# Sizes of the short closing chunks in the node phases of a three-phase GNN kernel

A Trainium2 kernel in raw Bass, reviewed for correctness before it was run.

## The reference

~~~python
import numpy as np
import jax
import jax.numpy as jnp
def _softmax(x, axis=-1):
    return jax.nn.softmax(x, axis=axis)
def _gelu(x):
    return jax.nn.gelu(x, approximate=True)
def _silu(x):
    return jax.nn.silu(x)
def _sigmoid(x):
    return jax.nn.sigmoid(x)
def _layernorm(x, axis=-1, eps=1e-05):
    m = jnp.mean(x, axis=axis, keepdims=True)
    v = jnp.var(x, axis=axis, keepdims=True)
    return (x - m) / jnp.sqrt(v + eps)
def _scatter_add(tgt, idx, src, axis=0):
    return tgt.at[idx].add(src)
def _segment_sum(src, seg, n):
    return jax.ops.segment_sum(src, seg, n)
kernel_name = 'mk_gnn_resnorm_d2_gnn_r8_27842c'
def setup_inputs(seed: int=0):
    np.random.seed(seed)
    _w = jnp.asarray
    def _rec_inputs():
        import jax
        import jax.numpy as jnp
        _gk = jax.random.key(seed)
        x = -0.0001006 + 1 * jax.random.normal(jax.random.fold_in(_gk, 1), (12500, 96), jnp.float32)
        src = jax.random.randint(jax.random.fold_in(_gk, 2), (200000,), 0, 12500, jnp.int32)
        dst = jax.random.randint(jax.random.fold_in(_gk, 3), (200000,), 0, 12500, jnp.int32)
        _o = jnp.argsort(dst, stable=True)
        src = src[_o]
        dst = dst[_o]
        edge_attr_17 = jax.random.uniform(jax.random.fold_in(_gk, 12), (200000, 17), jnp.float32, 0.0, 1)
        return (x, src, dst, edge_attr_17)
    x, src, dst, edge_attr_17 = _rec_inputs()
    def _L0_gnn_setup():
        import jax, jax.numpy as jnp
        import numpy as np
        N = 6250
        E = 100000
        D = 96
        ED = 17
        key = jax.random.key(seed)
        ks = jax.random.split(key, 12)
        x = jax.random.normal(ks[0], (N, D), dtype=jnp.float32)
        edge_index = jax.random.randint(ks[1], (2, E), 0, N, dtype=jnp.int64)
        edge_attr = jax.random.uniform(ks[2], (E, ED), dtype=jnp.float32)
        s = 1.0 / np.sqrt(ED)
        W1 = jax.random.uniform(ks[3], (D, ED), jnp.float32, -s, s)
        b1 = jax.random.uniform(ks[4], (D,), jnp.float32, -s, s)
        s = 1.0 / np.sqrt(D)
        W2 = jax.random.uniform(ks[5], (D, D), jnp.float32, -s, s)
        b2 = jax.random.uniform(ks[6], (D,), jnp.float32, -s, s)
        Ws = jax.random.uniform(ks[7], (D, D), jnp.float32, -s, s)
        bs = jax.random.uniform(ks[8], (D,), jnp.float32, -s, s)
        Wn = jax.random.uniform(ks[9], (D, D), jnp.float32, -s, s)
        bn = jax.random.uniform(ks[10], (D,), jnp.float32, -s, s)
        return {'x': x, 'edge_index': edge_index, 'edge_attr': edge_attr, 'W1': W1, 'b1': b1, 'W2': W2, 'b2': b2, 'Ws': Ws, 'bs': bs, 'Wn': Wn, 'bn': bn}
    _L0_gnn_all = _L0_gnn_setup()
    _L0_gnn_in = {k: v for k, v in _L0_gnn_all.items() if k in ('W1', 'b1', 'W2', 'b2', 'Ws', 'bs', 'Wn', 'bn')}
    del _L0_gnn_all
    def _L1_gnn_setup():
        import jax, jax.numpy as jnp
        import numpy as np
        N_NODES = 6250
        N_EDGES = 100000
        D_IN = 96
        D_HID = 96
        D_OUT = 96
        EPS = 1e-12
        def _sage_pool_layer(x, src, dst, Wp, bp, Ws, Wn, b, n_nodes):
            m = jax.nn.relu(x @ Wp + bp)
            msgs = m[src]
            agg = jax.ops.segment_max(msgs, dst, num_segments=n_nodes)
            agg = jnp.where(jnp.isfinite(agg), agg, 0.0)
            return x @ Ws + agg @ Wn + b
        def _l2norm(h):
            n = jnp.linalg.norm(h, axis=1, keepdims=True)
            return h / jnp.maximum(n, EPS)
        key = jax.random.key(seed)
        ks = jax.random.split(key, 16)
        x = jax.random.normal(ks[0], (N_NODES, D_IN), dtype=jnp.float32)
        src = jax.random.randint(ks[1], (N_EDGES,), 0, N_NODES)
        dst = jax.random.randint(ks[2], (N_EDGES,), 0, N_NODES)
        s = 1.0 / np.sqrt(D_IN)
        return {'x': x, 'src': src, 'dst': dst, 'Wp1': jax.random.normal(ks[3], (D_IN, D_IN), dtype=jnp.float32) * s, 'bp1': jnp.zeros((D_IN,), jnp.float32), 'Ws1': jax.random.normal(ks[4], (D_IN, D_HID), dtype=jnp.float32) * s, 'Wn1': jax.random.normal(ks[5], (D_IN, D_HID), dtype=jnp.float32) * s, 'b1': jnp.zeros((D_HID,), jnp.float32), 'Wp2': jax.random.normal(ks[6], (D_HID, D_HID), dtype=jnp.float32) * s, 'bp2': jnp.zeros((D_HID,), jnp.float32), 'Ws2': jax.random.normal(ks[7], (D_HID, D_OUT), dtype=jnp.float32) * s, 'Wn2': jax.random.normal(ks[8], (D_HID, D_OUT), dtype=jnp.float32) * s, 'b2': jnp.zeros((D_OUT,), jnp.float32)}
    _L1_gnn_all = _L1_gnn_setup()
    _L1_gnn_in = {k: v for k, v in _L1_gnn_all.items() if k in ('Wp1', 'bp1', 'Ws1', 'Wn1', 'b1', 'Wp2', 'bp2', 'Ws2', 'Wn2', 'b2')}
    del _L1_gnn_all
    return {'x': x, 'src': src, 'dst': dst, 'edge_attr_17': edge_attr_17, 'L0_gnn_W1': _L0_gnn_in['W1'], 'L0_gnn_b1': _L0_gnn_in['b1'], 'L0_gnn_W2': _L0_gnn_in['W2'], 'L0_gnn_b2': _L0_gnn_in['b2'], 'L0_gnn_Ws': _L0_gnn_in['Ws'], 'L0_gnn_bs': _L0_gnn_in['bs'], 'L0_gnn_Wn': _L0_gnn_in['Wn'], 'L0_gnn_bn': _L0_gnn_in['bn'], 'L1_gnn_Wp1': _L1_gnn_in['Wp1'], 'L1_gnn_bp1': _L1_gnn_in['bp1'], 'L1_gnn_Ws1': _L1_gnn_in['Ws1'], 'L1_gnn_Wn1': _L1_gnn_in['Wn1'], 'L1_gnn_b1': _L1_gnn_in['b1'], 'L1_gnn_Wp2': _L1_gnn_in['Wp2'], 'L1_gnn_bp2': _L1_gnn_in['bp2'], 'L1_gnn_Ws2': _L1_gnn_in['Ws2'], 'L1_gnn_Wn2': _L1_gnn_in['Wn2'], 'L1_gnn_b2': _L1_gnn_in['b2']}
def reference(x, src, dst, edge_attr_17, L0_gnn_W1, L0_gnn_b1, L0_gnn_W2, L0_gnn_b2, L0_gnn_Ws, L0_gnn_bs, L0_gnn_Wn, L0_gnn_bn, L1_gnn_Wp1, L1_gnn_bp1, L1_gnn_Ws1, L1_gnn_Wn1, L1_gnn_b1, L1_gnn_Wp2, L1_gnn_bp2, L1_gnn_Ws2, L1_gnn_Wn2, L1_gnn_b2):
    import jax
    import jax.numpy as jnp
    def _L0_gnn_ref(x, edge_index, edge_attr, W1, b1, W2, b2, Ws, bs, Wn, bn):
        import jax, jax.numpy as jnp
        import numpy as np
        N = 6250
        E = 100000
        D = 96
        ED = 17
        src, dst = (edge_index[0], edge_index[1])
        h = jax.nn.relu(edge_attr @ W1.T + b1)
        w = h @ W2.T + b2
        msg = w * x[src]
        agg = jax.ops.segment_sum(msg, dst, num_segments=x.shape[0])
        return jax.nn.relu(x @ Ws.T + bs + agg @ Wn.T + bn)
    def _L1_gnn_ref(x, src, dst, Wp1, bp1, Ws1, Wn1, b1, Wp2, bp2, Ws2, Wn2, b2):
        import jax, jax.numpy as jnp
        import numpy as np
        N_NODES = 6250
        N_EDGES = 100000
        D_IN = 96
        D_HID = 96
        D_OUT = 96
        EPS = 1e-12
        def _sage_pool_layer(x, src, dst, Wp, bp, Ws, Wn, b, n_nodes):
            m = jax.nn.relu(x @ Wp + bp)
            msgs = m[src]
            agg = jax.ops.segment_max(msgs, dst, num_segments=n_nodes)
            agg = jnp.where(jnp.isfinite(agg), agg, 0.0)
            return x @ Ws + agg @ Wn + b
        def _l2norm(h):
            n = jnp.linalg.norm(h, axis=1, keepdims=True)
            return h / jnp.maximum(n, EPS)
        n = x.shape[0]
        h = _sage_pool_layer(x, src, dst, Wp1, bp1, Ws1, Wn1, b1, n)
        h = jax.nn.relu(h)
        h = _l2norm(h)
        h = _sage_pool_layer(h, src, dst, Wp2, bp2, Ws2, Wn2, b2, n)
        h = _l2norm(h)
        return h
    edge_index = jnp.stack([src, dst])
    x = _layernorm(x + _L0_gnn_ref(x, edge_index, edge_attr_17, L0_gnn_W1, L0_gnn_b1, L0_gnn_W2, L0_gnn_b2, L0_gnn_Ws, L0_gnn_bs, L0_gnn_Wn, L0_gnn_bn), axis=-1)
    x = _layernorm(x + _L1_gnn_ref(x, src, dst, L1_gnn_Wp1, L1_gnn_bp1, L1_gnn_Ws1, L1_gnn_Wn1, L1_gnn_b1, L1_gnn_Wp2, L1_gnn_bp2, L1_gnn_Ws2, L1_gnn_Wn2, L1_gnn_b2), axis=-1)
    return x
_drawn_inputs = setup_inputs
def setup_inputs(seed=0):
    import zlib
    import numpy as np
    out = dict(_drawn_inputs(seed))
    spreads = {'L1_gnn_bp1': (0.0, 0.1),
     'L1_gnn_b1': (0.0, 0.1),
     'L1_gnn_bp2': (0.0, 0.1),
     'L1_gnn_b2': (0.0, 0.1)}
    factors = {}
    for name, (base, spread) in spreads.items():
        noise = np.random.default_rng([zlib.crc32(name.encode()), seed]).standard_normal(out[name].shape)
        drawn = base * np.exp(spread * noise) if base else spread * noise
        out[name] = jnp.asarray(drawn.astype(out[name].dtype))
    for name, factor in factors.items():
        out[name] = (out[name] * factor).astype(out[name].dtype)
    return out
~~~

## The kernel before

This version passed the check below.

~~~python
from contextlib import ExitStack
import numpy as np
import concourse.bass as bass
from concourse import mybir
ALU = mybir.AluOpType
ACT = mybir.ActivationFunctionType
AX = mybir.AxisListType
F32 = mybir.dt.float32
BF16 = mybir.dt.bfloat16
I32 = mybir.dt.int32
P = 128
N, E, D, ED = 12500, 200000, 96, 17
T = -(-E // P)
EP = P * T
G = 28
NB = -(-T // G)
GL = T - (NB - 1) * G
assert NB % 2 == 0
GQ = 4
NG = G // GQ
assert NG * ED <= P
HALF = 20
assert HALF % GQ == 0 and HALF < GL
NBLK = -(-N // P)
NP = NBLK * P
C = 7
SHORT = [7, 3, 3, 1]
SIZES = [C] * ((NBLK - sum(SHORT)) // C) + SHORT
NC = len(SIZES)
assert sum(SIZES) == NBLK and NC % 2 == 0
PEEL = len(SHORT) // 2 + 1
ZROW = EP
TURNS = NB // 2
CS = 4
assert CS * TURNS >= NBLK
D1 = D + 1
LN_EPS = 1e-5
L2_EPS = 1e-12
def parts(steps):
    return [(0, HALF), (HALF, steps)]
def steps_of(b):
    return GL if among_last(b, NB, 1) else G
def among_last(j, n, k):
    return isinstance(j, int) and j >= n - k
def size(j):
    return SIZES[j] if isinstance(j, int) else C
def start(j):
    return sum(SIZES[:j]) if isinstance(j, int) else j * C
def gathered_blocks(i, s, j):
    return sum(SIZES[s:j:2]) if isinstance(j, int) else i * C
def build(nc, src, dst, ea, x_rows, x_pm, xT, w1z, b1, w2a, wsa, wn, wpsa, out):
    with ExitStack() as ctx:
        def sb(name, shape, dt=F32):
            return ctx.enter_context(nc.sbuf_tensor(name, shape, dt))
        def sem(name):
            return ctx.enter_context(nc.semaphore(name))
        def sem2(name):
            return [sem(f"{name}{s}") for s in range(2)]
        states = nc.dram_tensor("states", (EP + 1, D), F32).ap()
        states_v = states[0:EP, :].rearrange("(p t) d -> p (t d)", p=P)
        m_tab = [nc.dram_tensor(f"m_tab{i}", (NP, D), F32).ap() for i in range(2)]
        m_tab_v = [m.rearrange("(k p) d -> p k d", p=P) for m in m_tab]
        self_tab = [nc.dram_tensor(f"self_tab{i}", (P, (TURNS * CS if i == 0 else NBLK) * D), F32).ap()
                    for i in range(3)]
        x1_tab = nc.dram_tensor("x1_tab", (P, NBLK * D), F32).ap()
        src_idx = sb("src_idx", [P, 2, G], I32)
        ring = sb("ring", [P, 2, G, D])
        run = sb("run", [P, 2, G, D])
        dst_i = sb("dst_i", [P, T], I32)
        dst_hi_i = sb("dst_hi_i", [P, T], I32)
        dst_lo_i = sb("dst_lo_i", [P, T], I32)
        dst_hi = sb("dst_hi", [P, T], BF16)
        dst_lo = sb("dst_lo", [P, T], BF16)
        keep = sb("keep", [P, T])
        keep_b = sb("keep_b", [P, 2, G])
        zeros_w = sb("zeros_w", [P, P], BF16)
        iota_i = sb("iota_i", [P, P], I32)
        iota = sb("iota", [P, P], BF16)
        hot_hi = sb("hot_hi", [P, G, NBLK], BF16)
        hot_lo = sb("hot_lo", [P, G, P], BF16)
        ea_sb = sb("ea_sb", [NG * ED, 2, GQ * P])
        hT = sb("hT", [D1, 2, GQ * P])
        w1z_sb = sb("w1z_sb", [NG * ED, NG, D])
        b1_sb = sb("b1_sb", [D, 1])
        w2a_sb = sb("w2a_sb", [D1, D])
        ident = sb("ident", [P, P])
        upper = sb("upper", [P, P])
        ones = sb("ones", [P, P])
        ends_f = sb("ends_f", [P, 2])
        ends_b = sb("ends_b", [P, 2, D])
        last_row = sb("last_row", [D, P])
        whole_row = sb("whole_row", [D, P])
        cont_row = sb("cont_row", [D, P])
        pass_row = sb("pass_row", [D, P])
        same_first = sb("same_first", [P, T])
        head_n = sb("head_n", [P, 1])
        head_base_i = sb("head_base_i", [P, 1], I32)
        head_base = sb("head_base", [P, 1])
        head_idx = sb("head_idx", [P, 1], I32)
        carry = sb("carry", [D, P + 1])
        carry_in = sb("carry_in", [D, P])
        head_rows = sb("head_rows", [P, D])
        head_fixed = sb("head_fixed", [P, D])
        hist = sb("hist", [P, NBLK])
        nodes_cum = sb("nodes_cum", [P, NBLK])
        end_a = sb("end_a", [P, NBLK])
        end_b = sb("end_b", [P, NBLK])
        some = sb("some", [P, NBLK])
        end_idx = sb("end_idx", [P, NBLK + 2 * C], I32)
        end_slot = sb("end_slot", [P, 2, C], I32)
        agg = sb("agg", [P, 2, C, D])
        aggT = sb("aggT", [D, 2, C * P])
        self_in = sb("self_in", [P, 2, C, D])
        res_in = sb("res_in", [P, 2, C, D])
        t1 = sb("t1", [P, C, D])
        t2 = sb("t2", [P, C, D])
        sq = sb("sq", [P, C, D])
        stat = sb("stat", [P, 3, C])
        bn = sb("bn", [P, C, 6])
        mean_var = sb("mean_var", [P, C, 2])
        scratch = sb("scratch", [P, 2])
        node_new = sb("node_new", [P, 2, C, D])
        nodeT = sb("nodeT", [D1, 2, C * P])
        xT_sb = sb("xT_sb", [D + 2, CS * P])
        pre_sb = sb("pre_sb", [P, CS, D])
        m_sb = sb("m_sb", [P, 2, C, D])
        self_out = sb("self_out", [P, 2, C, D])
        wsa_sb = sb("wsa_sb", [D + 2, D])
        wn_sb = sb("wn_sb", [D, 3, D])
        wpsa_sb = sb("wpsa_sb", [D1, 2, 2 * D])
        eps_col = sb("eps_col", [P, 1])
        zero_col = sb("zero_col", [P, 1])
        zrow = sb("zrow", [1, D])
        ps = [ctx.enter_context(nc.psum_tensor(f"ps{i}", [P, 512], F32)) for i in range(8)]
        ps_h, ps_w, ps_hist, ps_pre = ps[0:2], ps[2:4], ps[4], ps[6]
        ps_t, ps_o, ps_ms = ps[0:2], ps[2:4], ps[4:8]
        s_credit = sem("s_credit")
        idx_loaded = sem2("idx_loaded")
        dst_loaded, weights_loaded = sem("dst_loaded"), sem("weights_loaded")
        ea_loaded, xT_loaded = sem2("ea_loaded"), sem("xT_loaded")
        gathered = [[sem2(f"gathered{ph}_{s}_") for s in range(2)] for ph in range(3)]
        turn_begun = sem("turn_begun")
        step_done = sem("step_done")
        run_stored = [sem2(f"run_stored{s}_") for s in range(2)]
        h_ready, h_copied, w_ready, msg_done = sem("h_ready"), sem("h_copied"), sem("w_ready"), sem("msg_done")
        hot_ready, hist_added = sem("hot_ready"), sem("hist_added")
        consts_made, prep = sem("consts_made"), sem("prep")
        keep_copied = sem("keep_copied")
        ends_ready, rows_ready = sem("ends_ready"), sem("rows_ready")
        tables_ready = sem("tables_ready")
        last_T, carried, carry_ready, carry_back = sem("last_T"), sem("carried"), sem("carry_ready"), sem("carry_back")
        head_got, head_ready, head_put = sem("head_got"), sem("head_ready"), sem("head_put")
        hist_copied, hist_summed, end_step, end_ready = sem("hist_copied"), sem("hist_summed"), sem("end_step"), sem("end_ready")
        agg_gathered = sem2("agg_gathered")
        aggT_ready, aggT_copied = sem("aggT_ready"), sem("aggT_copied")
        o_ready, o_used = sem("o_ready"), sem("o_used")
        node_step, node_ready = sem("node_step"), sem("node_ready")
        var_in, std_ready = sem("var_in"), sem("std_ready")
        nodeT_ready, nodeT_copied = sem("nodeT_ready"), sem("nodeT_copied")
        ms_ready, m_copied, self_copied = sem("ms_ready"), sem("m_copied"), sem("self_copied")
        node_in, m_stored, self_stored, new_stored = sem2("node_in"), sem2("m_stored"), sem2("self_stored"), sem2("new_stored")
        pre_ready, pre_copied, pre_stored = sem("pre_ready"), sem("pre_copied"), sem("pre_stored")
        zero_ready, zero_stored = sem("zero_ready"), sem("zero_stored")
        block = ctx.enter_context(nc.Block())
        def in_pairs(eng, n, body, peel):
            with eng.Fori(0, n // 2 - peel) as i:
                for s in range(2):
                    body(i, s, i * 2 + s)
            for i in range(n // 2 - peel, n // 2):
                for s in range(2):
                    body(i, s, i * 2 + s)
        def flat(ap):
            return ap.rearrange("p c d -> p (c d)")
        @block.sync
        def _(sp):
            sp.sem_inc(step_done, 2 * G + 1)
            sp.sem_inc(h_copied, 2)
            sp.sem_inc(w_ready, 2)
            sp.sem_inc(msg_done, 2)
            sp.sem_inc(hist_added, 1)
            sp.sem_inc(pre_copied, 1)
            sp.sem_inc(pre_stored, 16)
            sp.sem_inc(nodeT_copied, 2)
            sp.sem_inc(aggT_copied, 2)
            sp.sem_inc(o_used, 1)
            sp.sem_inc(m_copied, 1)
            sp.sem_inc(self_copied, 1)
            for s in range(2):
                for h in range(2):
                    sp.sem_inc(run_stored[s][h], 16)
                sp.sem_inc(m_stored[s], 16)
                sp.sem_inc(self_stored[s], 16)
                sp.sem_inc(new_stored[s], 16)
            for s in range(2):
                sp.dma_start(src_idx[:, s, :], src[:, s * G:(s + 1) * G]).then_inc(idx_loaded[s], 16)
            sp.dma_start(dst_i[:, :], dst).then_inc(dst_loaded, 16)
            weights = [(wsa_sb[:, :], wsa), (w1z_sb[:, :, :], w1z), (b1_sb[:, :], b1), (w2a_sb[:, :], w2a),
                       (wn_sb[:, :, :], wn), (wpsa_sb[:, :, :], wpsa)]
            for to, of in weights:
                sp.dma_start(to, of).then_inc(weights_loaded, 16)
            for s in range(2):
                sp.dma_start(ea_sb[:, s, :], ea[:, s, :]).then_inc(ea_loaded[s], 16)
            sp.dma_start(xT_sb[0:D, :], xT[:, 0:CS * P]).then_inc(xT_loaded, 16)
            sp.wait_ge(zero_ready, 1)
            sp.dma_start(states[ZROW:ZROW + 1, :], zrow[:, :]).then_inc(zero_stored, 16)
            for ph in range(3):
                def edge(i, s, b):
                    load = not among_last(b, NB, 2)
                    if load:
                        for h, (g0, g1) in enumerate(parts(G)):
                            sp.wait_ge(gathered[ph][s][h], i * (16 * (g1 - g0)) + 16 * (g1 - g0))
                        sp.dma_start(src_idx[:, s, :], src[:, bass.ds((b + 2) * G, G)]).then_inc(idx_loaded[s], 16)
                    for h, (g0, g1) in enumerate(parts(steps_of(b))):
                        sp.wait_ge(step_done, b * G + (ph * T + 2 * G + 1 + g1))
                        if load and ph == 0 and h == 1:
                            sp.wait_ge(w_ready, b * NG + NG + 2)
                            sp.dma_start(ea_sb[:, s, :], ea[:, bass.ds(b + 2, 1), :].rearrange("a b c -> a (b c)")
                                         ).then_inc(ea_loaded[s], 16)
                        sp.dma_start(states_v[:, bass.ds(b * (G * D) + g0 * D, (g1 - g0) * D)],
                                     flat(run[:, s, g0:g1])).then_inc(run_stored[s][h], 16)
                    if ph == 0 and s == 0:
                        sp.wait_ge(pre_copied, i + 2)
                        sp.dma_start(self_tab[0][:, bass.ds(i * (CS * D), CS * D)], flat(pre_sb[:, :, :])).then_inc(pre_stored, 16)
                        if load:
                            sp.dma_start(xT_sb[0:D, :], xT[:, bass.ds((i + 1) * (CS * P), CS * P)]).then_inc(xT_loaded, 16)
                in_pairs(sp, NB, edge, 1)
                if ph < 2:
                    for s in range(2):
                        for h, (g0, g1) in enumerate(parts(G)):
                            short = G - GL if s == 1 and h == 1 else 0
                            sp.wait_ge(gathered[ph][s][h], 16 * ((g1 - g0) * TURNS - short))
                        sp.dma_start(src_idx[:, s, :], src[:, s * G:(s + 1) * G]).then_inc(idx_loaded[s], 16)
                def load_nodes(s, j):
                    n, cols = size(j), bass.ds(start(j) * D, size(j) * D)
                    sp.dma_start(flat(self_in[:, s, 0:n]), self_tab[ph][:, cols]).then_inc(node_in[s], 16)
                    if ph != 1:
                        x_in = x_pm if ph == 0 else x1_tab
                        sp.dma_start(flat(res_in[:, s, 0:n]), x_in[:, cols]).then_inc(node_in[s], 16)
                def node(i, s, j):
                    n, cols = size(j), bass.ds(start(j) * D, size(j) * D)
                    sp.wait_ge(node_ready, j + (ph * NC + 1))
                    if not among_last(j, NC, 2):
                        load_nodes(s, j + 2)
                    if ph != 1:
                        x_out = x1_tab if ph == 0 else out
                        sp.dma_start(x_out[:, cols], flat(node_new[:, s, 0:n])).then_inc(new_stored[s], 16)
                    if ph < 2:
                        sp.wait_ge(m_copied, j + (ph * NC + 2))
                        sp.dma_start(m_tab_v[ph][:, bass.ds(start(j), n), :], m_sb[:, s, 0:n]).then_inc(m_stored[s], 16)
                        sp.wait_ge(self_copied, j + (ph * NC + 2))
                        sp.dma_start(self_tab[ph + 1][:, cols], flat(self_out[:, s, 0:n])).then_inc(self_stored[s], 16)
                half = 16 * (NC // 2)
                if ph == 0:
                    sp.wait_ge(pre_stored, 16 * TURNS + 16)
                for s in range(2):
                    if ph:
                        sp.wait_ge(self_stored[s], half * ph + 16)
                    if ph == 2:
                        sp.wait_ge(new_stored[s], half + 16)
                for s in range(2):
                    load_nodes(s, s)
                in_pairs(sp, NC, node, PEEL)
            for s in range(2):
                sp.wait_ge(new_stored[s], half * 2 + 16)
        @block.gpsimd
        def _(pool):
            pool.memset(ones[:, :], 1.0).then_inc(prep, 1)
            pool.iota(iota_i[:, :], [[1, P]], base=0, channel_multiplier=0)
            pool.iota(head_base_i[:, :], [[1, 1]], base=-1, channel_multiplier=T)
            pool.wait_ge(prep, 1)
            pool.affine_select(out=ident[:, :], in_=ones[:, :], compare_op=ALU.is_equal, fill=0.0, base=0,
                               pattern=[[-1, P]], channel_multiplier=1)
            pool.affine_select(out=upper[:, :], in_=ones[:, :], compare_op=ALU.is_ge, fill=0.0, base=0,
                               pattern=[[1, P]], channel_multiplier=-1).then_inc(consts_made, 1)
            for ph in range(3):
                table = x_rows if ph == 0 else m_tab[ph - 1]
                if ph:
                    for s in range(2):
                        pool.wait_ge(m_stored[s], 16 * (NC // 2) * ph + 16)
                def gather(i, s, b):
                    pool.wait_ge(idx_loaded[s], i * 16 + (ph * 16 * (NB // 2) + 16))
                    pool.wait_ge(step_done, b * G + (ph * T + G + 1))
                    pool.sem_inc(turn_begun, 1)
                    for g in range(steps_of(b)):
                        pool.indirect_dma_start(ring[:, s, g, :], None, table,
                                                bass.IndirectOffsetOnAxis(src_idx[:, s, g:g + 1], 0)
                                                ).then_inc(gathered[ph][s][g >= HALF], 16)
                in_pairs(pool, NB, gather, 1)
                for s in range(2):
                    for h in range(2):
                        pool.wait_ge(run_stored[s][h], 16 * TURNS * (ph + 1) + 16)
                pool.wait_ge(tables_ready, 1)
                pool.wait_ge(zero_stored, 16)
                pool.indirect_dma_start(head_rows[:, :], None, states,
                                        bass.IndirectOffsetOnAxis(head_idx[:, 0:1], 0)).then_inc(head_got, 16)
                pool.wait_ge(head_ready, ph + 1)
                pool.indirect_dma_start(states, bass.IndirectOffsetOnAxis(head_idx[:, 0:1], 0),
                                        head_fixed[:, :], None).then_inc(head_put, 16)
                pool.wait_ge(head_put, 16 * (ph + 1))
                def node_gather(i, s, j):
                    pool.wait_ge(end_ready, j + (ph * NC + 1))
                    pool.wait_ge(aggT_copied, j + (ph * NC + 1))
                    pool.sem_inc(turn_begun, 1)
                    for c in range(size(j)):
                        pool.indirect_dma_start(agg[:, s, c, :], None, states,
                                                bass.IndirectOffsetOnAxis(end_slot[:, s, c:c + 1], 0)
                                                ).then_inc(agg_gathered[s], 16)
                in_pairs(pool, NC, node_gather, PEEL)
        @block.tensor
        def _(pe):
            pe.wait_ge(weights_loaded, 16 * 6)
            pe.wait_ge(tables_ready, 2)
            pe.wait_ge(consts_made, 1)
            pe.wait_ge(ends_ready, 1)
            for n in range(2):
                mm = nc.tensor.matmul(ps_ms[1][0:D, n * P:(n + 1) * P], ends_b[:, n, :], ident[:, :], start=True, stop=True)
            mm.then_inc(rows_ready, 1)
            def hidden(i, s, b, g):
                bank = (s * NG + g) % 2
                pe.wait_ge(h_copied, b * NG + (g + 1))
                nc.tensor.matmul(ps_h[bank][0:D, :], w1z_sb[:, g, :], ea_sb[:, s, :], start=True, stop=True
                                 ).then_inc(h_ready, 1)
            def weight(i, s, b, g):
                bank = (s * NG + g) % 2
                pe.wait_ge(h_copied, b * NG + (g + 3))
                pe.wait_ge(msg_done, b * NG + (g + 1))
                for q in range(GQ):
                    mm = nc.tensor.matmul(ps_w[bank][:, q * D:(q + 1) * D], hT[:, bank, q * P:(q + 1) * P],
                                          w2a_sb[:, :], start=True, stop=True)
                mm.then_inc(w_ready, 1)
            def edge(i, s, b):
                pe.wait_ge(ea_loaded[s], i * 16 + 16)
                groups = -(-steps_of(b) // GQ)
                hidden(i, s, b, 0)
                for g in range(1, groups):
                    hidden(i, s, b, g)
                    weight(i, s, b, g - 1)
                weight(i, s, b, groups - 1)
                pe.wait_ge(hot_ready, b + 1)
                for g in range(steps_of(b)):
                    mm = nc.tensor.matmul(ps_hist[:, 0:NBLK], hot_lo[:, g, :], hot_hi[:, g, :],
                                          start=False, stop=False, skip_group_check=True)
                mm.then_inc(hist_added, 1)
                if s == 0:
                    pe.wait_ge(xT_loaded, i * 16 + 16)
                    pe.wait_ge(pre_copied, i + 1)
                    for c in range(CS):
                        mm = nc.tensor.matmul(ps_pre[:, c * D:(c + 1) * D], xT_sb[:, c * P:(c + 1) * P], wsa_sb[:, :],
                                              start=True, stop=True)
                    mm.then_inc(pre_ready, 1)
            nc.tensor.matmul(ps_hist[:, 0:NBLK], zeros_w[:, :], zeros_w[:, 0:NBLK], start=True, stop=False, skip_group_check=True)
            in_pairs(pe, NB, edge, 1)
            pe.wait_ge(hist_copied, 1)
            nc.tensor.matmul(ps_ms[1][:, 0:NBLK], upper[:, :], hist[:, :], start=True, stop=True)
            nc.tensor.matmul(ps_ms[1][:, P:P + NBLK], ones[:, :], hist[:, :], start=True, stop=True).then_inc(hist_summed, 1)
            for ph in range(3):
                pe.wait_ge(step_done, (ph + 1) * T + 2 * G + 1)
                pe.transpose(ps_t[0][0:D, 0:P], run[:, 1, GL - 1, :], ident[:, :]).then_inc(last_T, 1)
                pe.wait_ge(carry_ready, ph + 1)
                pe.transpose(ps_t[1][:, 0:D], carry_in[:, :], ident[0:D, 0:D]).then_inc(carry_back, 1)
                pe.wait_ge(head_ready, ph + 1)
                def agg_transposes(i, s, j):
                    n = size(j)
                    pe.wait_ge(agg_gathered[s], gathered_blocks(i, s, j) * 16 + (ph * sum(SIZES[s::2]) + n) * 16)
                    if ph < 2:
                        pe.wait_ge(nodeT_copied, j + (ph * NC + 1))
                    for c in range(n):
                        mm = pe.transpose(ps_t[c // 4][0:D, (c % 4) * P:(c % 4 + 1) * P], agg[:, s, c, :], ident[:, :])
                    mm.then_inc(aggT_ready, 1)
                def agg_products(i, s, j):
                    pe.wait_ge(aggT_copied, j + (ph * NC + 3))
                    pe.wait_ge(o_used, j + (ph * NC + 1))
                    for c in range(size(j)):
                        mm = nc.tensor.matmul(ps_o[c // 4][:, (c % 4) * D:(c % 4 + 1) * D], aggT[:, s, c * P:(c + 1) * P],
                                              wn_sb[:, ph, :], start=True, stop=True)
                    mm.then_inc(o_ready, 1)
                def node_transposes(i, s, j):
                    pe.wait_ge(node_ready, j + (ph * NC + 1))
                    for c in range(size(j)):
                        mm = pe.transpose(ps_t[c // 4][0:D, (c % 4) * P:(c % 4 + 1) * P], node_new[:, s, c, :], ident[:, :])
                    mm.then_inc(nodeT_ready, 1)
                def node_products(i, s, j):
                    pe.wait_ge(nodeT_copied, j + (ph * NC + 3))
                    pe.wait_ge(m_copied, j + (ph * NC + 1))
                    pe.wait_ge(self_copied, j + (ph * NC + 1))
                    for c in range(size(j)):
                        mm = nc.tensor.matmul(ps_ms[c // 2][:, (c % 2) * 2 * D:(c % 2 + 1) * 2 * D],
                                              nodeT[:, s, c * P:(c + 1) * P], wpsa_sb[:, ph, :], start=True, stop=True)
                    mm.then_inc(ms_ready, 1)
                def both(i, s, j):
                    ahead = not among_last(j, NC, 2)
                    node_transposes(i, s, j)
                    if ahead:
                        agg_transposes(i + 1, s, j + 2)
                    node_products(i, s, j)
                    if ahead:
                        agg_products(i + 1, s, j + 2)
                def agg_only(i, s, j):
                    agg_transposes(i, s, j)
                    agg_products(i, s, j)
                if ph < 2:
                    for s in range(2):
                        agg_only(0, s, s)
                    in_pairs(pe, NC, both, PEEL)
                else:
                    in_pairs(pe, NC, agg_only, PEEL)
        @block.scalar
        def _(act):
            act.wait_ge(weights_loaded, 16 * 6)
            act.wait_ge(tables_ready, 2)
            def edge(i, s, b):
                for g in range(-(-steps_of(b) // GQ)):
                    bank = (s * NG + g) % 2
                    act.wait_ge(h_ready, b * NG + (g + 1))
                    act.wait_ge(w_ready, b * NG + (g + 1))
                    nc.scalar.activation(hT[0:D, bank, :], ps_h[bank][0:D, :], ACT.Relu, bias=b1_sb[:, 0:1]
                                         ).then_inc(h_copied, 1)
                if s == 0:
                    act.wait_ge(pre_ready, i + 1)
                    act.wait_ge(pre_stored, i * 16 + 16)
                    nc.scalar.activation(flat(pre_sb[:, :, :]), ps_pre[:, 0:CS * D], ACT.Copy).then_inc(pre_copied, 1)
            in_pairs(act, NB, edge, 1)
            for ph in range(3):
                def root(count, j, eps):
                    n = size(j)
                    of = mean_var[:, 0:n, 1] if eps is eps_col else stat[:, 0, 0:n]
                    act.wait_ge(var_in, count)
                    nc.scalar.activation(stat[:, 1, 0:n], of, ACT.Sqrt, bias=eps[:, 0:1]).then_inc(std_ready, 1)
                def copy_blocks(to, n):
                    for c0 in range(0, n, 4):
                        c1 = min(n, c0 + 4)
                        last = nc.scalar.activation(to[:, c0 * P:c1 * P], ps_t[c0 // 4][0:D, 0:(c1 - c0) * P], ACT.Copy)
                    return last
                def copy_agg(i, s, j):
                    act.wait_ge(aggT_ready, j + (ph * NC + 1))
                    copy_blocks(aggT[:, s, :], size(j)).then_inc(aggT_copied, 1)
                    if not among_last(j, NC, 2):
                        nc.scalar.activation(end_slot[:, s, :], end_idx[:, bass.ds(start(j + 2), C)], ACT.Copy
                                             ).then_inc(end_ready, 1)
                def copy_nodes(i, s, j):
                    act.wait_ge(nodeT_ready, j + (ph * NC + 1))
                    copy_blocks(nodeT[0:D, s, :], size(j)).then_inc(nodeT_copied, 1)
                def copy_products(i, s, j):
                    act.wait_ge(ms_ready, j + (ph * NC + 1))
                    act.wait_ge(m_stored[s], i * 16 + (ph * 16 * (NC // 2) + 16))
                    n = size(j)
                    banks = range(-(-n // 2))
                    ms = [ps_ms[q][:, 0:min(2, n - 2 * q) * 2 * D].rearrange("p (w d) -> p w d", d=2 * D) for q in banks]
                    for q in banks:
                        last = nc.scalar.activation(m_sb[:, s, 2 * q:min(2 * q + 2, n), :], ms[q][:, :, 0:D],
                                                    ACT.Relu, bias=zero_col[:, 0:1])
                    last.then_inc(m_copied, 1)
                    act.wait_ge(self_stored[s], i * 16 + (ph * 16 * (NC // 2) + 16))
                    for q in banks:
                        last = nc.scalar.activation(self_out[:, s, 2 * q:min(2 * q + 2, n), :], ms[q][:, :, D:2 * D], ACT.Copy)
                    last.then_inc(self_copied, 1)
                if ph < 2:
                    eps = eps_col if ph == 0 else zero_col
                    def both(i, s, j):
                        copy_nodes(i, s, j)
                        if not among_last(j, NC, 2):
                            copy_agg(i + 1, s, j + 2)
                        if not among_last(j, NC, 1):
                            root(j + (ph * NC + 2), j + 1, eps)
                        copy_products(i, s, j)
                    copy_agg(0, 0, 0)
                    copy_agg(0, 1, 1)
                    root(ph * NC + 1, 0, eps)
                    in_pairs(act, NC, both, PEEL)
                else:
                    def roots(i, s, j):
                        if not among_last(j, NC, 1):
                            copy_agg(i + s, 1 - s, j + 1)
                        root(j * 2 + (2 * NC + 1), j, zero_col)
                        root(j * 2 + (2 * NC + 2), j, eps_col)
                    copy_agg(0, 0, 0)
                    in_pairs(act, NC, roots, PEEL)
        @block.vector
        def _(dve):
            done = [0]
            def chain(ins):
                done[0] += 1
                ins.then_inc(end_step, 1)
                dve.wait_ge(end_step, done[0])
            v = nc.vector
            chain(v.memset(run[:, 1, G - 1, :], 0.0))
            v.memset(zrow[:, :], 0.0).then_inc(zero_ready, 1)
            v.memset(zeros_w[:, :], 0.0)
            v.memset(eps_col[:, :], LN_EPS)
            v.memset(zero_col[:, :], 0.0)
            v.memset(nodeT[D:D1, :, :], 1.0)
            v.memset(xT_sb[D:D + 2, :], 1.0)
            v.memset(carry[:, 0:1], 0.0)
            v.memset(cont_row[:, 0:1], 0.0)
            v.memset(keep[:, 0:1], 0.0)
            v.memset(end_idx[:, NBLK:], 0)
            v.memset(hT[D:D1, :, :], 1.0)
            v.memset(head_rows[:, 0:1], 0.0).then_inc(tables_ready, 2)
            dve.wait_ge(dst_loaded, 16)
            dve.wait_ge(consts_made, 1)
            v.tensor_copy(ends_f[:, 0:1], dst_i[:, 0:1])
            chain(v.tensor_copy(ends_f[:, 1:2], dst_i[:, T - 1:T]))
            v.tensor_scalar(ends_b[:, 0, :], ones[:, 0:D], ends_f[:, 0:1], None, ALU.mult)
            v.tensor_scalar(ends_b[:, 1, :], ones[:, 0:D], ends_f[:, 1:2], None, ALU.mult).then_inc(ends_ready, 1)
            v.tensor_tensor(keep[:, 1:T], dst_i[:, 1:T], dst_i[:, 0:T - 1], ALU.is_equal)
            v.tensor_scalar(dst_hi_i[:, :], dst_i[:, :], 7, None, ALU.arith_shift_right)
            chain(v.tensor_scalar(dst_lo_i[:, :], dst_i[:, :], P - 1, None, ALU.bitwise_and))
            v.tensor_copy(dst_hi[:, :], dst_hi_i[:, :])
            v.tensor_copy(dst_lo[:, :], dst_lo_i[:, :])
            v.tensor_copy(head_base[:, :], head_base_i[:, :])
            v.tensor_copy(iota[:, :], iota_i[:, :])
            chain(v.tensor_scalar(same_first[:, :], dst_i[:, :], ends_f[:, 0:1], None, ALU.is_equal))
            chain(v.tensor_reduce(head_n[:, :], same_first[:, :], AX.X, ALU.add))
            v.tensor_tensor(head_idx[:, :], head_n[:, :], head_base[:, :], ALU.add)
            dve.wait_ge(rows_ready, 1)
            chain(v.tensor_copy(last_row[:, :], ps_ms[1][0:D, P:2 * P]))
            v.tensor_tensor(cont_row[:, 1:P], ps_ms[1][0:D, 1:P], last_row[:, 0:P - 1], ALU.is_equal)
            chain(v.tensor_tensor(whole_row[:, :], ps_ms[1][0:D, 0:P], last_row[:, :], ALU.is_equal))
            chain(v.tensor_tensor(pass_row[:, :], whole_row[:, :], cont_row[:, :], ALU.mult))
            for ph in range(3):
                merge = ALU.add if ph == 0 else ALU.max
                def edge(i, s, b):
                    steps = steps_of(b)
                    dve.wait_ge(step_done, b * G + (ph * T + G + 1))
                    v.tensor_scalar(keep_b[:, s, 0:steps], keep[:, bass.ds(b * G, steps)], 0.0, None, ALU.add).then_inc(keep_copied, 1)
                    if ph == 0:
                        dve.wait_ge(hist_added, b + 1)
                        v.tensor_tensor(hot_hi[:, 0:steps, :], iota[:, 0:NBLK].unsqueeze(1).to_broadcast([P, steps, NBLK]),
                                        dst_hi[:, bass.ds(b * G, steps)].unsqueeze(2).to_broadcast([P, steps, NBLK]),
                                        ALU.is_equal)
                        v.tensor_tensor(hot_lo[:, 0:steps, :], iota[:, :].unsqueeze(1).to_broadcast([P, steps, P]),
                                        dst_lo[:, bass.ds(b * G, steps)].unsqueeze(2).to_broadcast([P, steps, P]), ALU.is_equal
                                        ).then_inc(hot_ready, 1)
                    dve.wait_ge(keep_copied, b + (ph * NB + 1))
                    for g in range(steps):
                        for h, (g0, g1) in enumerate(parts(steps)):
                            if g == g0:
                                full = parts(G)[h][1] - g0
                                dve.wait_ge(gathered[ph][s][h], i * (16 * full) + 16 * (g1 - g0))
                                dve.wait_ge(run_stored[s][h], i * 16 + (ph * 16 * TURNS + 16))
                        if ph == 0 and g % GQ == 0:
                            n, g_end = g // GQ, min(g + GQ, steps)
                            dve.wait_ge(w_ready, b * NG + (n + 3))
                            v.tensor_tensor(flat(ring[:, s, g:g_end]), ps_w[(s * NG + n) % 2][:, 0:(g_end - g) * D],
                                            flat(ring[:, s, g:g_end]), ALU.mult).then_inc(msg_done, 1)
                            dve.wait_ge(msg_done, b * NG + (n + 3))
                        before = run[:, s, g - 1, :] if g else run[:, 1 - s, G - 1, :]
                        dve.wait_ge(step_done, b * G + (ph * T + 2 * G + 1 + g))
                        v.scalar_tensor_tensor(run[:, s, g, :], before, keep_b[:, s, g:g + 1], ring[:, s, g, :],
                                               ALU.mult, merge).then_inc(step_done, 1)
                in_pairs(dve, NB, edge, 1)
                if ph == 0:
                    dve.wait_ge(hist_added, NB + 1)
                    v.tensor_copy(hist[:, :], ps_hist[:, 0:NBLK]).then_inc(hist_copied, 1)
                dve.wait_ge(last_T, ph + 1)
                v.tensor_tensor_scan(carry[:, 1:P + 1], pass_row[:, :], ps_t[0][0:D, 0:P], 0.0, ALU.mult, merge
                                     ).then_inc(carried, 1)
                dve.wait_ge(carried, ph + 1)
                v.tensor_tensor(carry_in[:, :], cont_row[:, :], carry[:, 0:P], ALU.mult).then_inc(carry_ready, 1)
                if ph == 0:
                    dve.wait_ge(hist_summed, 1)
                    chain(v.tensor_tensor_scan(nodes_cum[:, :], ones[:, 0:NBLK], ps_ms[1][:, P:P + NBLK], 0.0, ALU.mult, ALU.add))
                    chain(v.tensor_tensor(end_a[:, :], nodes_cum[:, :], ps_ms[1][:, P:P + NBLK], ALU.subtract))
                    chain(v.tensor_tensor(end_b[:, :], ps_ms[1][:, 0:NBLK], end_a[:, :], ALU.add))
                    v.tensor_scalar(end_a[:, :], end_b[:, :], -float(ZROW + 1), None, ALU.add)
                    chain(v.tensor_scalar(some[:, :], hist[:, :], 0.0, None, ALU.is_gt))
                    chain(v.tensor_tensor(end_b[:, :], end_a[:, :], some[:, :], ALU.mult))
                    chain(v.tensor_scalar(end_idx[:, 0:NBLK], end_b[:, :], float(ZROW), None, ALU.add))
                for s in range(2):
                    v.tensor_copy(end_slot[:, s, :], end_idx[:, s * C:(s + 1) * C]).then_inc(end_ready, 1)
                dve.wait_ge(head_got, 16 * (ph + 1))
                dve.wait_ge(carry_back, ph + 1)
                v.tensor_tensor(head_fixed[:, :], ps_t[1][:, 0:D], head_rows[:, :], merge).then_inc(head_ready, 1)
                n_in = 32 if ph != 1 else 16
                base_in = [0, 32 * (NC // 2), 48 * (NC // 2)][ph]
                n_steps = [4, 5, 7][ph]
                base_steps = [0, 4 * NC, 9 * NC][ph]
                def node(i, s, j):
                    at, n = [0], size(j)
                    def link(ins):
                        at[0] += 1
                        ins.then_inc(node_step, 1)
                        dve.wait_ge(node_step, j * n_steps + (base_steps + at[0]))
                    def wide(k):
                        return stat[:, k, 0:n].unsqueeze(2).to_broadcast([P, n, D])
                    def layer_norm(out_ap, count):
                        for c in range(n):
                            last = v.bn_stats(bn[:, c, :], t1[:, c, :])
                        link(last)
                        v.memset(scratch[:, 1:2], 0.0)
                        for c in range(n):
                            last = v.bn_aggr(mean_var[:, c, :], bn[:, c, :])
                        last.then_inc(var_in, 1)
                        dve.wait_ge(std_ready, count)
                        link(v.reciprocal(stat[:, 2, 0:n], stat[:, 1, 0:n]))
                        for c in range(n):
                            last = v.tensor_scalar(out_ap[:, c, :], t1[:, c, :], mean_var[:, c, 0:1], stat[:, 2, c:c + 1],
                                                   ALU.subtract, ALU.mult)
                        last.then_inc(node_ready, 1)
                    def l2_scale(count):
                        link(v.tensor_tensor(sq[:, 0:n, :], t2[:, 0:n, :], t2[:, 0:n, :], ALU.mult))
                        v.tensor_reduce(stat[:, 0, 0:n], sq[:, 0:n, :], AX.X, ALU.add).then_inc(var_in, 1)
                        dve.wait_ge(std_ready, count)
                        link(v.tensor_scalar(stat[:, 0, 0:n], stat[:, 1, 0:n], L2_EPS, None, ALU.max))
                        link(v.reciprocal(stat[:, 2, 0:n], stat[:, 0, 0:n]))
                    dve.wait_ge(o_ready, j + (ph * NC + 1))
                    dve.wait_ge(node_in[s], i * n_in + (base_in + n_in))
                    before = t2 if ph == 2 else t1
                    for c0 in range(0, n, 4):
                        c1 = min(n, c0 + 4)
                        last = v.tensor_tensor(flat(before[:, c0:c1]), ps_o[c0 // 4][:, 0:(c1 - c0) * D],
                                               flat(self_in[:, s, c0:c1]), ALU.add)
                    link(last)
                    v.memset(scratch[:, 0:1], 0.0).then_inc(o_used, 1)
                    if ph == 0:
                        link(v.scalar_tensor_tensor(t1[:, 0:n, :], t1[:, 0:n, :], 0.0, res_in[:, s, 0:n], ALU.max, ALU.add))
                        dve.wait_ge(new_stored[s], i * 16 + 16)
                        layer_norm(node_new[:, s], j + 1)
                    elif ph == 1:
                        link(v.tensor_scalar(t2[:, 0:n, :], t1[:, 0:n, :], 0.0, None, ALU.max))
                        l2_scale(j + (NC + 1))
                        v.tensor_tensor(node_new[:, s, 0:n], t2[:, 0:n, :], wide(2), ALU.mult).then_inc(node_ready, 1)
                    else:
                        l2_scale(j * 2 + (2 * NC + 1))
                        for c in range(n):
                            last = v.scalar_tensor_tensor(t1[:, c, :], t2[:, c, :], stat[:, 2, c:c + 1], res_in[:, s, c, :],
                                                          ALU.mult, ALU.add)
                        link(last)
                        dve.wait_ge(new_stored[s], i * 16 + (16 * (NC // 2) + 16))
                        layer_norm(node_new[:, s], j * 2 + (2 * NC + 2))
                    assert at[0] == n_steps
                    dve.wait_ge(node_ready, j + (ph * NC + 1))
                in_pairs(dve, NC, node, PEEL)
def kernel(**inputs):
    from concourse import bacc
    from concourse.bass_utils import run_bass_kernel_spmd
    a = {k: np.asarray(v) for k, v in inputs.items()}
    f32, i32 = np.float32, np.int32
    def rows(x, n, fill=0):
        pad = np.full((n - x.shape[0],) + x.shape[1:], fill, x.dtype)
        return np.concatenate([x, pad])
    def steps(x):
        x = x.reshape((P, T) + x.shape[1:])
        return np.concatenate([x, np.zeros((P, NB * G - T) + x.shape[2:], x.dtype)], 1)
    src = steps(rows(a["src"], EP))
    dst = rows(a["dst"], EP, NP).reshape(P, T)
    ea = steps(rows(a["edge_attr_17"], EP)).reshape(P, NB, NG, GQ, ED).transpose(2, 4, 1, 3, 0).reshape(NG * ED, NB, GQ * P)
    x = rows(a["x"], NP)
    x_pm = x.reshape(NBLK, P, D).transpose(1, 0, 2).reshape(P, NBLK * D)
    w1z = np.zeros((NG * ED, NG, D), f32)
    for g in range(NG):
        w1z[g * ED:(g + 1) * ED, g] = a["L0_gnn_W1"].T
    w2a = np.concatenate([a["L0_gnn_W2"].T, a["L0_gnn_b2"][None]])
    wsa = np.concatenate([a["L0_gnn_Ws"].T, a["L0_gnn_bs"][None], a["L0_gnn_bn"][None]])
    wn = np.stack([a["L0_gnn_Wn"].T, a["L1_gnn_Wn1"], a["L1_gnn_Wn2"]], 1)
    wpsa = np.stack([np.concatenate([np.concatenate([a[f"L1_gnn_Wp{n}"], a[f"L1_gnn_bp{n}"][None]]),
                                     np.concatenate([a[f"L1_gnn_Ws{n}"], a[f"L1_gnn_b{n}"][None]])], 1) for n in (1, 2)], 1)
    arrays = {"src": src, "dst": dst, "ea": ea, "x_pm": x_pm, "xT": rows(x, TURNS * CS * P).T, "w1z": w1z,
              "b1": a["L0_gnn_b1"][:, None], "w2a": w2a, "wsa": wsa, "wn": wn, "wpsa": wpsa, "x_rows": x}
    arrays = {k: np.ascontiguousarray(v) for k, v in arrays.items()}
    nc = bacc.Bacc("TRN2", target_bir_lowering=False, num_devices=1)
    aps = {k: nc.dram_tensor(k, v.shape, mybir.dt.from_np(v.dtype), kind="ExternalInput").ap() for k, v in arrays.items()}
    out = nc.dram_tensor("out", (P, NBLK * D), F32, kind="ExternalOutput").ap()
    build(nc, **aps, out=out)
    r = run_bass_kernel_spmd(nc, [arrays], core_ids=[0])
    got = np.asarray(r.results[0]["out"])
    return got.reshape(P, NBLK, D).transpose(1, 0, 2).reshape(NP, D)[:N]
~~~

## The change

The node phases process 98 blocks of 128 nodes in chunks of at most seven blocks, and the last chunks are short so that the pipeline drains quickly. The change replaces the tail 7, 3, 3, 1 with 5, 5, 2, 2. The block total, the number of chunks and the number of peeled pairs stay the same, and each buffer slot now receives 49 blocks. The tail steps down evenly, so the final gathers, transposes and products are spread better over the two slots.

~~~diff
--- before.py
+++ after.py
@@ -23,9 +23,9 @@
 assert HALF % GQ == 0 and HALF < GL
 NBLK = -(-N // P)
 NP = NBLK * P
 C = 7
-SHORT = [7, 3, 3, 1]
+SHORT = [5, 5, 2, 2]
 SIZES = [C] * ((NBLK - sum(SHORT)) // C) + SHORT
 NC = len(SIZES)
 assert sum(SIZES) == NBLK and NC % 2 == 0
 PEEL = len(SHORT) // 2 + 1
~~~

## The check

The check is the build for the chip, then a run in the instruction-level simulator with its race detector on. The run must end, and the outputs must be finite and agree with the reference within bounds. The ways it can end:

A. it passes
B. a data race: two accesses to the same memory (SBUF, PSUM or DRAM) that nothing orders, a PSUM bank conflict among them
C. a semaphore race: a wait that different increments can meet, or an increment or clear that is not ordered with a wait and can change what the wait sees
D. deadlock or hang: instructions wait on each other for ever, whether the build finds the cycle, the simulator stops, or the run times out
E. NaN or inf turns up in an output or on the way
F. wrong values: finite, but they differ from the reference by more than the check allows
G. a read of memory that was never written or still holds another tile's data, or an access out of bounds
H. the build refuses the kernel: no space, an operand or instruction that the hardware rules do not allow, or a check of the builder such as low-precision accumulation
I. the chip stops the program with an error

## The review, before the run

**Sizes.** `NBLK` is 98. `SIZES` is twelve sevens followed by 5, 5, 2, 2, so `NC` is 16 and both asserts hold. `PEEL` is 3, so `in_pairs` runs `Fori(0, 5)` with symbolic j = 0..9 and unrolls j = 10..15 with integers. For a symbolic j, `size` returns 7 and `start` returns `j * C`. Every index formed in the loop, lookahead included, must therefore stay where `start(k) == 7*k`. The true starts are start(12) = 84, start(13) = 89, start(14) = 94 and start(15) = 96. The rule holds up to k = 12. The old tail began with 7, so it held up to k = 13.

**Lookahead of each engine at the last symbolic trip, j = 9.**
- SP `load_nodes(s, j + 2)` reaches chunk 11, size 7, start 77. Safe.
- PE `agg_transposes(i + 1, s, j + 2)` reaches chunk 11. `gathered_blocks` gives 5*7 = 35, which equals `sum(SIZES[1:11:2])`. Safe.
- Pool `node_gather` uses only its own j. Safe.
- ACT `both` calls `copy_agg(i + 1, s, j + 2)`, and `copy_agg` looks two further: `end_idx[:, bass.ds(start(j + 2), C)]`. At j = 9 the inner j is 11 and still symbolic, so `among_last` returns False and the start is that of chunk 13, computed as 13*7 = 91. The true start is now 89.

**Consequence.** In phases 0 and 1, `end_slot[:, 1, :]` for chunk 13 holds end indices of blocks 91..97. Pool gathers `size(13)` = 5 columns, blocks 91..95. SP, PE and DVE treat chunk 13 as blocks 89..93 for `self_in`, `res_in`, `m_tab` and the output. Nodes 11392..12031 (640 of 12500) therefore receive the aggregate of the node 256 places later.

Chunk 12 (start 84, from symbolic j = 8) and chunks 14 and 15 (from integer calls) are right. Phase 2 is right in itself, because `roots` calls `copy_agg(i + s, 1 - s, j + 1)` and the last symbolic start is 12*7 = 84. It still inherits wrong `x1_tab`, `self_tab` and `m_tab` rows. Neighbour maxima spread the error to many other nodes.

**Does anything fail earlier?**
- Bounds: columns 91..97 lie inside `end_idx`, which has 112 columns. The integer case reaches 96 + 7 = 103, also inside, and the tail is memset to 0.
- Uninitialised reads: all 98 index columns are computed. Each index names a row of `states` that was stored, or `ZROW`. The gathered rows are finite.
- `agg_gathered`: each slot receives 49*16 per phase. The waits use `sum(SIZES[s::2])` = 49 for both slots, and the integer prefixes match Pool's `size(j)`. No hang.
- `end_ready`, `aggT_copied`, `o_used`, `node_ready`, `m_stored`, `self_stored` and `new_stored` count chunks, and the chunk count is unchanged.
- `end_slot` reuse: ACT overwrites it after `aggT_ready`, which follows the finished gathers. Only the content is wrong.
- PSUM: size 5 uses two banks of `ps_t` and `ps_o` and three of `ps_ms`. Size 2 uses one of each. The orderings through `nodeT_copied`, `aggT_copied` and `o_used` do not depend on size.
- Shapes: `min(2, n - 2 * q)` gives 2, 2, 1 for n = 5, and `copy_blocks` handles 4 + 1. Nothing for the build to refuse.
- DVE chains: sizes 5 and 2 follow the same paths as the former 7, 3 and 1, and `n_steps` is independent of size.

**Numerics.** A substituted 96-wide aggregate enters `Wn` and then a layer norm. The error is of the order of the signal, far above rounding, and finite.

The place that deserves the least trust is the double lookahead in `copy_agg`. It requires `SIZES[12]` to be `C`, and no assert states that.

A 2%, B 2%, C 1%, D 1%, E 1%, F 91%, G 1%, H 1%, I 0%.

Forecast: F.

## The result

The version gave wrong values.

~~~text
output 0 (12500, 96): relative error 6.629e-02 (under 2e-2 is asked for); farthest at (11785, 28): -2.1075327396392822 for -0.0870329812169075
~~~

## The repair

A later version passed the same check. Against the failing version:

~~~diff
--- before.py
+++ after.py
@@ -24,11 +24,11 @@
 NBLK = -(-N // P)
 NP = NBLK * P
 C = 7
-SHORT = [5, 5, 2, 2]
+SHORT = [5, 4, 3, 2]
 SIZES = [C] * ((NBLK - sum(SHORT)) // C) + SHORT
 NC = len(SIZES)
 assert sum(SIZES) == NBLK and NC % 2 == 0
-PEEL = len(SHORT) // 2 + 1
+PEEL = len(SHORT) // 2 + 2
 ZROW = EP
 TURNS = NB // 2
 CS = 4
~~~

## Which parts matter

Each of these was run through the same check:

- only the part of the repair at lines 27 to 27 (from `SHORT = [5, 5, 2, 2]`) of the failing version: gave wrong values, as before
- only the part of the repair at lines 31 to 31 (from `PEEL = len(SHORT) // 2 + 1`) of the failing version: passed the check

## Why

The fault is one index on the ACT engine, formed where `start` takes its symbolic form. `start(j)` returns `sum(SIZES[:j])` for an integer j and `j * C` for a loop variable. The two agree only while every chunk before j has size 7. With `SHORT = [5, 5, 2, 2]`, `SIZES` is twelve sevens and then 5, 5, 2, 2. The true starts of chunks 12, 13, 14 and 15 are 84, 89, 94 and 96, while `j * C` gives 91 for chunk 13.

`PEEL = len(SHORT) // 2 + 1` is 3, so `in_pairs` runs `Fori(0, 5)` and j is symbolic from 0 to 9. In phases 0 and 1, `both` calls `copy_agg(i + 1, s, j + 2)`. `copy_agg` itself then reads `end_idx[:, bass.ds(start(j + 2), C)]`. The total lookahead is four chunks, so trip i = 4, s = 1 (j = 9) fetches the indices of chunk 13 from column 91 instead of 89.

Chunk 13 is handled everywhere else as j = 13, an integer, so its self terms, residuals and output go to blocks 89 to 93. Its aggregates come from blocks 91 to 95, which is 256 nodes too far. All these indices are valid and the data finite, so nothing stops and no ordering is broken.

The tool's farthest element agrees: row 11785 is in block 92 (11785 = 92 * 128 + 9), inside nodes 11392 to 12031. With the old tail `[7, 3, 3, 1]`, chunk 12 was still a seven, so start(13) was 91 in both forms and the same lookahead was right.

The line that cures it is `PEEL = len(SHORT) // 2 + 2`. With `PEEL` = 4 the loop covers j = 0 to 7. The last symbolic fetch is then for chunk 11, whose start is 77 in both forms. The steps j = 8 to 15 are unrolled with integers, so chunk 13's start comes from `sum(SIZES[:13])`, which is 89. This removes the wrong address itself and does not merely quiet the check. The run of this part alone, with `[5, 5, 2, 2]` kept, passed.

The other line, `SHORT = [5, 4, 3, 2]`, does not bear on the fault. It still begins with 5, so start(13) is still 89 against a symbolic 91, and the run with that part alone gave wrong values as before.

The evidence does not divide the relative error of 6.629e-02 between the 640 wrongly fed nodes and what spreads from them. Wrong phase-0 and phase-1 rows enter `m_tab` and can reach other nodes through gathers; no run shows how much. An assert tying the lookahead to the first short chunk would state the condition; not run.

## On a chip

Yes. The wrong column offset is built into the loop's index expression, so a chip would gather the same wrong rows and return finite wrong values with nothing to flag it. This rests on the kernel's code; no chip run is shown.

## The review in hindsight

The review forecast the right case. The step that decided it was to bound `start(k) == 7*k` at k = 12 and then follow each engine's lookahead at the last symbolic trip, including the second one hidden inside `copy_agg`. It named chunk 13, columns 91 against 89 and nodes 11392 to 12031, and the reported row 11785 lies in that range.

One sentence is right for the reviewed code but narrower than the condition behind it: "It requires `SIZES[12]` to be `C`, and no assert states that." It holds for `PEEL` = 3, and a larger peel lifts it. The passing run with `[5, 5, 2, 2]` and `PEEL` = 4 has `SIZES[12]` = 5. The real condition joins the peel, the lookahead and the first short chunk: the last symbolic j plus four must not exceed the index of the first short chunk, which is 12 here and was 13 with the old tail. The review's own numbers contained that condition, and stating it would have pointed to the peel as a remedy.

## What to carry to other kernels

When a loop uses a closed form such as `j * C` for the regular trips and a table for an irregular tail, find the furthest index any engine forms from the last symbolic trip, adding up lookahead across nested calls. The peel must keep that index where the closed form and the table agree. A new tail can keep every total, count and assert and still break this; here the outcome was finite wrong data with no ordering error.
